# A change to a kernel

A Trainium2 kernel in Tile. Each change is traced through the code before it is run; then its result is given, and at the end why.

## The inputs

The reference program's inputs, by name, type and shape:

~~~text
L0_attn_x: float32 [2, 1024, 512]
L0_attn_Wq: float32 [512, 512]
L0_attn_bq: float32 [512]
L0_attn_Bq: float32 [16, 512]
L0_attn_Aq: float32 [512, 16]
L0_attn_Wk: float32 [512, 512]
L0_attn_bk: float32 [512]
L0_attn_Bk: float32 [16, 512]
L0_attn_Ak: float32 [512, 16]
L0_attn_Wv: float32 [512, 512]
L0_attn_bv: float32 [512]
L0_attn_Bv: float32 [16, 512]
L0_attn_Av: float32 [512, 16]
L0_attn_Wo: float32 [512, 512]
L0_attn_bo: float32 [512]
L0_attn_Bo: float32 [16, 512]
L0_attn_Ao: float32 [512, 16]
L0_ffn_Wg: float32 [512, 8]
L0_ffn_W1: float32 [8, 512, 704]
L0_ffn_W3: float32 [8, 512, 704]
L0_ffn_W2: float32 [8, 704, 512]
L0_ffn_sw1: float32 [512, 704]
L0_ffn_sw3: float32 [512, 704]
L0_ffn_sw2: float32 [704, 512]
~~~

## The kernel

This version passes the check below. Parts that the changes do not touch are left out, as marked.

~~~python
# ... lines 1 to 4 stand in the diff
from concourse.masks import make_identity
from concourse._compat import with_exitstack
F32 = mybir.dt.float32
F32R = mybir.dt.float32r
I32 = mybir.dt.int32
AF = mybir.ActivationFunctionType
ALU = mybir.AluOpType
AX = mybir.AxisListType
PSUM = bass.MemoryType.PSUM
DRAM = bass.MemoryType.DRAM
P = 128
B, L, D = 2, 1024, 512
T = B * L
NH, HD = 16, 32
NG = 4
KC = D // P
R = 16
LORA = 0.5
# ... lines 23 to 30 stand in the diff
@with_exitstack
def kernel_body(
    ctx, tc, xT, x, wT, bqk, bvo, lB, lAT, wg, w13, w2, s13, s2, out
):
    nc = tc.nc
    pe, act, dve, pool, sp = nc.tensor, nc.scalar, nc.vector, nc.gpsimd, nc.sync
    def f(ap):
        return ap.bitcast(F32)
    const = ctx.enter_context(tc.tile_pool(name="const", bufs=1, side="left"))
# ... lines 40 to 45 stand in the diff
    pool.memset(ones32, 1.0)
# ... lines 47 to 54 stand in the diff
    Qs = [stk.tile([98, 4, 512], F32R, name=f"qs{i}") for i in range(3)]
    for k_ in Ks:
        pool.memset(f(k_[96:98, :, :]), -1.0)
    qk_d = {}
    for w in range(2):
        for b in range(B):
            for g in range(NG):
                for hl in range(2):
                    qk_d[w, b, g, hl] = dram.tile([P, L], F32, name=f"qkd{w}{b}{g}{hl}")
    v_d = [dram.tile([L, D], F32, name=f"vd{b}") for b in range(B)]
    def load_k(g):
        kt = Ks[g % 2]
        for blk, hl in ((0, 0), (1, 1), (2, 0)):
            sp.dma_start(
                out=f(kt[32 * blk : 32 * blk + 32]),
                in_=qk_d[1, g // NG, g % NG, hl].rearrange("(h p) t -> p h t", p=32),
            )
    def load_q(u):
        g, qb = u // 2, u % 2
        for blk, hl in ((0, 0), (1, 0), (2, 1)):
            sp.dma_start(
                out=f(Qs[u % 3][32 * blk : 32 * blk + 32]),
                in_=qk_d[0, g // NG, g % NG, hl].rearrange("(h p) t -> p h t", p=32)[
# ... lines 78 to 87 stand in the diff
        sp.dma_start(out=lA_sb, in_=lAT)
        wh = [wp.tile([P, KC, D], F32R, name=f"wh{i}") for i in range(3)] + [wo_h]
        wl = [wp.tile([P, KC, D], F32R, name=f"wl{i}") for i in range(3)] + [wo_l]
        bv_bc = wp.tile([P, D], F32, name="bv_bc")
# ... lines 92 to 98 stand in the diff
        def prep_w(i, raws):
            for k in range(KC):
                lp = ps.tile([P, D], F32, name=f"lp{i}{k}", tag="ps")
                pe.matmul(
                    lp, lB_sb[:, i, k * P : k * P + P], lA_sb[:, i, :], start=True, stop=True
                )
                dve.scalar_tensor_tensor(raws[k], lp, LORA, raws[k], ALU.mult, ALU.add)
                act.copy(wh[i][:, k, :], raws[k])
                dve.tensor_tensor(wl[i][:, k, :], raws[k], f(wh[i][:, k, :]), ALU.subtract)
# ... lines 108 to 114 stand in the diff
                act.copy(hi, raw)
                dve.tensor_tensor(lo, raw, f(hi), ALU.subtract)
                res.append((hi, lo))
            return res
        def proj_qk(tb, xs, w, g):
            b, c0 = tb // 2, (tb % 2) * 512
            o = ps.tile([P, 512], F32, name=f"o{tb}{w}{g}", tag="ps")
            n = 0
            for k in range(KC):
                hi, lo = xs[k]
                a = wh[w][:, k, g * P : g * P + P]
                c = wl[w][:, k, g * P : g * P + P]
# ... lines 127 to 132 stand in the diff
            act.activation(oh, o, AF.Identity, bias=bias)
            dve.scalar_tensor_tensor(ol, o, bias, f(oh), ALU.add, ALU.subtract)
            sp.dma_start(out=qk_d[w, b, g, 0][:, c0 : c0 + 512], in_=f(oh))
            sp.dma_start(out=qk_d[w, b, g, 1][:, c0 : c0 + 512], in_=f(ol))
        def proj_v(tb, xs, t4):
            o = ps.tile([P, 512], F32, name=f"v{tb}{t4}", tag="ps")
            n = 0
            for k in range(KC):
                hi, lo = (z[:, t4 * P : t4 * P + P] for z in xs[k])
# ... lines 142 to 151 stand in the diff
        xs = load_x(0)
# ... lines 153 to 160 stand in the diff
                prep_w(2, load_w(2))
            for t4 in range(4):
                proj_v(tb, xs, t4)
            if tb == 0:
                prep_w(3, load_w(3))
            if tb < 3:
                xs = load_x(tb + 1)
            if tb == 1:
                load_k(0)
                load_q(0)
# ... lines 171 to 245 stand in the diff
            for pr in range(2):
                sb = big.tile([P, 2, 512], F32, name=f"st{t}_{pr}", tag="st")
                for j in range(2):
                    h = pr * 2 + j
                    pe.matmul(
                        sb[:, j, :],
                        Ks[g % 2][:, h, kc * P : kc * P + P],
                        Qs[u % 3][:, h, :],
# ... lines 254 to 263 stand in the diff
            if kc == 0:
                avs[u] = avp.tile([P, 512], F32, name=f"av{u}", tag="av")
            for h in range(4):
                pe.matmul(
                    avs[u][32 * h : 32 * h + 32, :],
                    vts[g][:, kc, 32 * h : 32 * h + 32],
                    pts[t, h // 2][:, h % 2, :],
                    start=kc == 0,
                    stop=kc == 7,
# ... lines 273 to 287 stand in the diff
            parts.append(lambda h: accs[u, h // 2][:, h % 2, :])
            for i, pf in enumerate(parts):
                for h in range(4):
                    pe.matmul(
                        sm[32 * h : 32 * h + 32, :],
                        ones32,
                        pf(h),
                        start=i == 0,
                        stop=i == len(parts) - 1,
# ... lines 297 to 303 stand in the diff
            dve.tensor_tensor(at_l[:, g % NG, cs], avt, f(at_h[:, g % NG, cs]), ALU.subtract)
        def load_v(g):
            vts[g] = ap.tile([P, 8, P], F32, name=f"vt{g}", tag="vt", bufs=2)
            sp.dma_start(
                out=vts[g],
                in_=v_d[g // NG].rearrange("(c p) d -> p c d", p=P)[
                    :, :, (g % NG) * P : (g % NG) * P + P
                ],
            )
        def load_res(b):
            for i in range(8):
                r0 = b * L + i * P
                sp.dma_start(out=x1[b][:, i, 0:D], in_=x[r0 : r0 + P, :])
                pool.tensor_tensor(x1[b][:, i, 0:D], x1[b][:, i, 0:D], bo_bc, ALU.add)
        def oproj(b, i):
            o = one.tile([P, 512], F32, name=f"op{b}{i}", tag="one")
            n = 0
            for k in range(KC):
                hi = at_h[:, k, i * P : i * P + P]
                lo = at_l[:, k, i * P : i * P + P]
                for lhs, rhs in ((hi, wo_h), (lo, wo_h), (hi, wo_l)):
                    pe.matmul(o, lhs, rhs[:, k, :], start=n == 0, stop=n == 11)
                    n += 1
            row = x1[b][:, i, 0:D]
            dve.tensor_tensor(row, o, row, ALU.add)
# ... lines 329 to 336 stand in the diff
                if u >= 1 and u + 2 < NU:
                    load_q(u + 2)
                if u % 2 == 0 and 2 <= u and u // 2 + 1 < B * NG:
                    load_k(u // 2 + 1)
                if u % 2 == 0 and u // 2 + 1 < B * NG:
                    load_v(u // 2 + 1)
                if u % 8 == 5:
# ... lines 344 to 404 stand in the diff
        nw = 1 if c == 5 else 2
        for j in range(nw):
            n = 0
            for k in range(KC):
                ws = [wt[:, q, (k * nw + j) * P : (k * nw + j) * P + P] for q in range(2)]
                for lhs, rhs in ((ws[0], xt[0]), (ws[0], xt[1]), (ws[1], xt[0])):
                    pe.matmul(
                        hp[:, j * 256 : j * 256 + 256], lhs, rhs[:, k, :],
                        start=n == 0, stop=n == 11,
                    )
                    n += 1
        hs = fr.tile([P, 2, 256], F32R, name=f"hs{e}_{blk}_{c}", tag="hs", bufs=7)
        sl = fr.tile([P, 256], F32, name=f"sl{e}_{blk}_{c}", tag="sl", bufs=2)
        if c < 5:
            act.activation(sl, hp[:, 0:256], AF.Silu)
            dve.tensor_tensor(sl, hp[:, 256:512], sl, ALU.mult)
            act.copy(hs[:, 0, :], sl)
            dve.tensor_tensor(hs[:, 1, :], sl, f(hs[:, 0, :]), ALU.subtract)
        else:
            act.activation(sl[64:128], hp[0:64, 0:256], AF.Silu)
            dve.tensor_tensor(sl[64:128], hp[64:128, 0:256], sl[64:128], ALU.mult)
            act.copy(hs[0:64, 0, :], sl[64:128])
            act.copy(hs[64:128, 1, :], sl[64:128])
            dve.tensor_tensor(
                hs[64:128, 0, :], sl[64:128], f(hs[64:128, 1, :]), ALU.subtract
            )
        return hs
    def ffn2(e, blk, hss, half):
        o = bank(f"y{e}_{blk}_{half}", "y", 2)
        cs = slice(half * P, half * P + P)
        n = 0
        for c in range(6):
            hs, wt = hss[c], wchunk[e, 6 + c]
            if c < 5:
                mm = (
                    (hs[:, 0, cs], wt[:, 0, :]),
                    (hs[:, 1, cs], wt[:, 0, :]),
                    (hs[:, 0, cs], wt[:, 1, :]),
                )
            else:
                mm = ((hs[:, 0, cs], wt[:, 0, :]), (hs[0:64, 0, cs], wt[0:64, 1, :]))
            for lhs, rhs in mm:
# ... lines 447 to 506 stand in the diff
        def t2(nm):
            return fl.tile([P, NT], F32, name=nm)
        def t1(nm):
            return fl.tile([P, E], F32, name=nm)
        def bc(a):
            return a.rearrange("p (t o) -> p t o", o=1).to_broadcast([P, NT, E])
        tt = dve.tensor_tensor
        mx, sm, gate = t2("mx"), t2("rsum"), t2("gate")
        dve.tensor_reduce(mx, lg, AX.X, ALU.max)
        ex = t3("ex")
        tt(ex, lg, bc(mx), ALU.subtract)
        act.activation(ex, ex, AF.Exp)
        dve.tensor_reduce(sm, ex, AX.X, ALU.add)
        dve.reciprocal(gate, sm)
        oh, fv = t3("oh"), t2("fv")
        tt(oh, lg, bc(mx), ALU.is_equal)
        tt(oh, oh, efirst, ALU.mult)
# ... lines 524 to 529 stand in the diff
            pe.matmul(pt_[:, : n * w], onesq, src, start=True, stop=True)
            a = fl.tile([P, n, w], F32, name=f"sca{nm}")
            c = fl.tile([P, n, w], F32, name=f"scb{nm}")
            dve.tensor_copy(a, pt_[:, : n * w].rearrange("p (t e) -> p t e", e=w))
            sh = 1
            while sh < n:
                dve.tensor_copy(c[:, :sh, :], a[:, :sh, :])
                tt(c[:, sh:, :], a[:, sh:, :], a[:, : n - sh, :], ALU.add)
                a, c = c, a
                sh *= 2
            piv = pi[:, : n * w].rearrange("p (t e) -> p t e", e=w)
            dve.tensor_copy(dst[:, 0:1, :], piv[:, 0:1, :])
# ... lines 542 to 548 stand in the diff
        dve.tensor_scalar(keep, ps1, float(CAP), None, ALU.is_le)
        tt(oh, oh, erow, ALU.mult)
        dve.tensor_reduce(flat, oh, AX.X, ALU.add)
        tt(flat, flat, ps1, ALU.add)
        for b in range(B):
            tt(
                x1[b][:, :, D : D + 1],
                gate[:, b * 8 : b * 8 + 8].rearrange("p (t o) -> p t o", o=1),
                keep[:, b * 8 : b * 8 + 8].rearrange("p (t o) -> p t o", o=1),
                ALU.mult,
# ... lines 559 to 565 stand in the diff
        dve.tensor_scalar(filled, tot[:, NT - 1, :], float(CAP), None, ALU.min)
        ca, cb = t1("ca"), t1("cb")
        dve.memset(ca[:, 0:1], 0.0)
        dve.tensor_scalar(ca[:, 1:], filled[:, : E - 1], -1.0, float(CAP), ALU.mult, ALU.add)
        sh = 1
        while sh < E:
            dve.tensor_copy(cb[:, :sh], ca[:, :sh])
            tt(cb[:, sh:], ca[:, sh:], ca[:, : E - sh], ALU.add)
# ... lines 574 to 576 left out
        tt(
            ge, bc(rank),
            ca.rearrange("p (o e) -> p o e", o=1).to_broadcast([P, NT, E]), ALU.is_gt,
        )
        tt(
            ge, ge,
            filled.rearrange("p (o e) -> p o e", o=1).to_broadcast([P, NT, E]), ALU.mult,
        )
        ds_ = t2("dslot")
        dve.tensor_reduce(ds_, ge, AX.X, ALU.add)
        tt(ds_, ds_, rank, ALU.add)
        tt(flat, flat, ds_, ALU.subtract)
        tt(flat, flat, keep, ALU.mult)
        tt(flat, flat, ds_, ALU.add)
        dve.tensor_scalar(slot_i, flat, -1.0, None, ALU.add)
        for i in range(NT):
            pool.indirect_dma_start(
                out=xd_d,
                out_offset=bass.IndirectOffsetOnAxis(ap=slot_i[:, i : i + 1], axis=0),
# ... lines 596 to 614 stand in the diff
                out_offset=bass.IndirectOffsetOnAxis(ap=slot_i[:, i : i + 1], axis=0),
# ... lines 616 to 682 stand in the diff
    import concourse.bacc as bacc
    from concourse.bass_utils import run_bass_kernel_spmd
    g = lambda n: np.asarray(inputs[n])
    a = lambda n: g("L0_attn_" + n)
    m = lambda n: g("L0_ffn_" + n)
    def pack13(w1, w3):
        w1 = w1.reshape(KC, P, H).transpose(1, 0, 2)
        w3 = w3.reshape(KC, P, H).transpose(1, 0, 2)
        cs = []
        for c in range(6):
            s = slice(c * P, min(c * P + P, H))
            cs.append(np.concatenate([w1[:, :, s], w3[:, :, s]], axis=2).reshape(P, -1))
        return np.concatenate(cs, axis=1)
    def pack2(w):
        cs = [w[c * P : c * P + P] for c in range(5)]
        cs.append(np.concatenate([w[640:], w[640:]], axis=0))
        return np.concatenate(cs, axis=1)
    x = a("x").reshape(T, D)
    arrays = {
        "xT": x.reshape(4, 512, KC, P).transpose(0, 2, 3, 1),
        "x": x,
        "wT": np.stack([a("W" + n).T.reshape(KC, P, D) for n in "qkvo"]),
# ... lines 705 to 729 left out
~~~

## The check

Each version is built for the chip and then run in the instruction-level simulator with its race detector on. The run must end, and the outputs must be finite and agree with the reference within bounds. A version can fail by a data race, a semaphore race, a deadlock, NaN or inf, wrong values, a read of memory that it has not written, or a refusal by the build. The simulator fills memory that was never written with NaN and refuses most reads of bytes that still belong to an earlier tile. Tile gives a tile its slot at its first write; tiles of one tag take their slots in the order in which the code first writes them, while other ready work may be reordered; a deadlock over slots is found when the kernel is built. The race detector takes semaphore waits and drains, with what follows from them, as order. Queue order serves between TensorE's matmuls and transposes, except in the row-tile case below; on another engine it does not order a compute instruction's write after an earlier compute instruction's read, whatever the distance. It also counts as data races, when nothing orders them, two engines on one PSUM bank and 32-partition quadrant, reads included; two matmuls from different row tiles of one tiling mode into one bank and quadrant; and two Pool instructions in which different Q7 cores both read or both write the same 16 partitions, the cores being counted from each operand's start partition. A wait on an engine's compute instruction covers its earlier compute instructions. Most reads of SBUF or PSUM bytes last written under another tensor's name are refused, padding included.

## Change 1, to the kernel above

~~~diff
--- before.py
+++ after.py
@@ -1,4 +1,5 @@
 from contextlib import ExitStack
+from itertools import cycle
 import concourse.bass as bass
 import concourse.tile as tile
 from concourse import mybir
@@ -23,8 +24,21 @@
 SCALE = HD ** -0.5
 E, CAP, H = 8, 256, 704
 EPS = 1e-5
+RSEED = 0x5F3759DF - 0x400000 + 0x40000000
 NT = T // P
 LEAD = 11
+PTB = 11
+MAN1 = {mybir.EngineType.PE}
+MAN3 = {mybir.EngineType.PE}
+DIRECT = (3, 7)
+FIN = 1
+NRM = 7
+XTB = 5
+RB = 2
+BTB = 4
+AHEAD = 5
+W2_AT = {2: (0, 1), 3: (2,), 4: (3,), 5: (4, 5)}
+MPJ, MPP = 0, 3
 W13 = 5 * 1024 + 512
 W2W = 6 * 512
 XW = D + 2
@@ -40,6 +54,8 @@
     dram = ctx.enter_context(tc.tile_pool(name="dram", bufs=1, space=DRAM))
     x1p0 = ctx.enter_context(tc.tile_pool(name="x1p0", bufs=1, side="left"))
     x1a = x1p0.tile([P, 8, XW], F32, name="x1a")
+    x1p1 = ctx.enter_context(tc.tile_pool(name="x1p1", bufs=1, side="right"))
+    x1b = x1p1.tile([P, 8, XW], F32, name="x1b")
     ident = const.tile([P, P], F32, name="ident")
     make_identity(nc, ident)
     ones32 = const.tile([P, 32], F32, name="ones32")
@@ -47,8 +63,12 @@
     bqk_sb = const.tile([P, 8], F32, name="bqk_sb")
     bo_bc = const.tile([P, D], F32, name="bo_bc")
     att_left = ExitStack()
-    wop = att_left.enter_context(tc.tile_pool(name="wop", bufs=1, side="left"))
     stk = att_left.enter_context(tc.tile_pool(name="stk", bufs=1, side="left"))
+    mp_ = att_left.enter_context(tc.tile_pool(name="mp_", bufs=2, side="left"))
+    att_right = ExitStack()
+    wop = att_right.enter_context(tc.tile_pool(name="wop", bufs=1, side="right"))
+    one_ps = ExitStack()
+    one = one_ps.enter_context(tc.tile_pool(name="one", bufs=3, space=PSUM))
     wo_h = wop.tile([P, KC, D], F32R, name="wo_h")
     wo_l = wop.tile([P, KC, D], F32R, name="wo_l")
     Ks = [stk.tile([98, 4, 1024], F32R, name=f"ks{i}") for i in range(2)]
@@ -78,10 +98,55 @@
                     :, :, qb * 512 : qb * 512 + 512
                 ],
             )
-    with ExitStack() as ph1:
+    NU = B * NG * 2
+    mts, pts, avs, accs, vts = {}, {}, {}, {}, {}
+    def s1_step(s, part=None):
+        u, j = s // 8, s % 8
+        g = u // 2
+        if j == 0 and part in (None, 0):
+            mts[u] = mp_.tile([P, 32], F32, name=f"mt{u}", tag="mt", bufs=2)
+        h = j // 2
+        for qt in (2 * (j % 2), 2 * (j % 2) + 1):
+            for kh in range(2):
+                if part not in (None, 2 * (qt % 2) + kh):
+                    continue
+                s1 = one.tile([P, 512], F32, name=f"s1_{u}_{h}_{qt}_{kh}", tag="one")
+                pe.matmul(
+                    s1,
+                    Qs[u % 3][0:96, h, qt * P : qt * P + P],
+                    Ks[g % 2][0:96, h, kh * 512 : kh * 512 + 512],
+                    start=True,
+                    stop=True,
+                )
+                c = (h * 4 + qt) * 2 + kh
+                dve.tensor_reduce(mts[u][:, c : c + 1], s1, AX.X, ALU.max)
+        if j == MPJ and part in (None, MPP) and u:
+            finish_max(u - 1)
+    def finish_max(u):
+        m2 = mp_.tile([P, 16], F32, name=f"m2_{u}", tag="m2", bufs=2)
+        dve.tensor_reduce(
+            m2, mts[u].rearrange("p (a b) -> p a b", b=2), AX.X, ALU.max
+        )
+        mp = one.tile([P, 512], F32, name=f"mp{u}", tag="one")
+        pe.transpose(mp[0:16, 0:P], m2, ident)
+        mh = mp_.tile([16, P], F32R, name=f"mh{u}", tag="mh", bufs=2)
+        ml = mp_.tile([16, P], F32R, name=f"ml{u}", tag="ml", bufs=2)
+        act.copy(mh, mp[0:16, 0:P])
+        dve.tensor_tensor(ml, mp[0:16, 0:P], f(mh), ALU.subtract)
+        for i, m_ in enumerate((mh, ml)):
+            sp.dma_start(
+                out=f(Qs[u % 3][96 + i : 97 + i, :, :]).rearrange(
+                    "o h (q t) -> o (h q) t", t=P
+                ),
+                in_=f(m_),
+            )
+    with ExitStack() as ph1, tc.manual_schedule(engines=MAN1):
         wp = ph1.enter_context(tc.tile_pool(name="wp", bufs=1, side="right"))
         sg = ph1.enter_context(tc.tile_pool(name="sg", bufs=2, side="right"))
-        ps = ph1.enter_context(tc.tile_pool(name="ps1", bufs=6, space=PSUM))
+        ps = ph1.enter_context(tc.tile_pool(name="ps1", bufs=5, space=PSUM))
+        wraw_s = cycle([x1b[:, i, 0:D] for i in range(8)])
+        xraw_s = cycle([x1a[:, i, 0:D] for i in range(4)])
+        vv_s = cycle([x1a[:, i, 0:D] for i in range(4, 8)])
         lB_sb = wp.tile([R, 4, D], F32, name="lB_sb")
         lA_sb = wp.tile([R, 4, D], F32, name="lA_sb")
         sp.dma_start(out=lB_sb, in_=lB)
@@ -92,7 +157,7 @@
         def load_w(i):
             raws = []
             for k in range(KC):
-                raw = sg.tile([P, D], F32, name=f"wraw{i}{k}", tag="wraw", bufs=4)
+                raw = next(wraw_s)
                 sp.dma_start(out=raw, in_=wT[i, k])
                 raws.append(raw)
             return raws
@@ -108,7 +173,7 @@
         def load_x(tb):
             res = []
             for k in range(KC):
-                raw = sg.tile([P, 512], F32, name=f"xraw{tb}{k}", tag="xraw", bufs=3)
+                raw = next(xraw_s)
                 sp.dma_start(out=raw, in_=xT[tb, k])
                 hi = sg.tile([P, 512], F32R, name=f"xh{tb}{k}", tag="xh", bufs=6)
                 lo = sg.tile([P, 512], F32R, name=f"xl{tb}{k}", tag="xl", bufs=6)
@@ -127,6 +192,8 @@
                 for lhs, rhs in ((a, hi), (a, lo), (c, hi)):
                     pe.matmul(o, lhs, rhs, start=n == 0, stop=n == 11)
                     n += 1
+                    if n % 6 == 0:
+                        pre_s1(tb)
             bias = bqk_sb[:, w * 4 + g : w * 4 + g + 1]
             oh = sg.tile([P, 512], F32R, name=f"oh{tb}{w}{g}", tag="oh")
             ol = sg.tile([P, 512], F32R, name=f"ol{tb}{w}{g}", tag="ol")
@@ -142,10 +209,19 @@
                 for lhs, rhs in ((hi, wh[2]), (lo, wh[2]), (hi, wl[2])):
                     pe.matmul(o, lhs, rhs[:, k, :], start=n == 0, stop=n == 11)
                     n += 1
-            vv = sg.tile([P, 512], F32, name=f"vv{tb}{t4}", tag="vv")
+                    if n % 6 == 0:
+                        pre_s1(tb)
+            vv = next(vv_s)
             dve.tensor_tensor(vv, o, bv_bc, ALU.add)
             r0 = (tb % 2) * 512 + t4 * P
             sp.dma_start(out=v_d[tb // 2][r0 : r0 + P, :], in_=vv)
+        pre = iter(range(2 * LEAD))
+        def pre_s1(tb):
+            if tb == 3:
+                for i in pre:
+                    for part in (2 * (i % 2), 2 * (i % 2) + 1):
+                        s1_step(i // 2, part)
+                    break
         r0 = load_w(0)
         sp.dma_start(out=bqk_sb, in_=bqk)
         prep_w(0, r0)
@@ -153,8 +229,8 @@
         prep_w(1, load_w(1))
         for tb in range(4):
             for g in range(NG):
-                proj_qk(tb, xs, 0, g)
-                proj_qk(tb, xs, 1, g)
+                for w in range(2):
+                    proj_qk(tb, xs, w, g)
             if tb == 0:
                 sp.dma_start(out=bv_bc, in_=bvo[0:1, :].partition_broadcast(P))
                 sp.dma_start(out=bo_bc, in_=bvo[1:2, :].partition_broadcast(P))
@@ -171,75 +247,145 @@
                 load_q(1)
                 load_k(1)
                 load_q(2)
-    x1p1 = ctx.enter_context(
-        tc.tile_pool(name="x1p1", bufs=1, side="right", reuse_waits="tile")
-    )
-    x1b = x1p1.tile([P, 8, XW], F32, name="x1b")
+    po, rt, xts = {}, {}, {}
+    NB = T // 256
+    def p3(nm, side):
+        return ctx.enter_context(tc.tile_pool(name=nm, bufs=1, side=side, reuse_waits="tile"))
+    def bank(nm, tag, bufs):
+        if po["ps"] is one:
+            tag, bufs = "one", 3
+        return po["ps"].tile([P, 512], F32, name=nm, tag=tag, bufs=bufs)
+    def new_xt(nm):
+        return (
+            po['flx'].tile([P, KC, 256], F32R, name=f"xth{nm}", tag="xth", bufs=XTB),
+            po['flx'].tile([P, KC, 256], F32R, name=f"xtl{nm}", tag="xtl", bufs=XTB),
+        )
+    def xpose(xt, half, row, nm):
+        tp = bank(f"tp{nm}_{half}", "tp", 2)
+        for k in range(KC):
+            pe.transpose(tp[:, k * P : k * P + P], row[:, k * P : k * P + P], ident)
+        cs = slice(half * P, half * P + P)
+        tv = tp.rearrange("p (k t) -> p k t", k=KC)
+        act.copy(xt[0][:, :, cs], tv)
+        dve.tensor_tensor(xt[1][:, :, cs], tv, f(xt[0][:, :, cs]), ALU.subtract)
+    def router_setup():
+        fl = po["fl"]
+        wgf = fl.tile([P, KC, E], F32, name="wgf")
+        sp.dma_start(out=wgf, in_=wg)
+        wgr = fl.tile([P, KC, 2, 2 * E], F32R, name="wgr")
+        pool.memset(f(wgr), 0.0)
+        act.copy(wgr[:, :, 0, 0:E], wgf)
+        dve.tensor_tensor(wgr[:, :, 0, E : 2 * E], wgf, f(wgr[:, :, 0, 0:E]), ALU.subtract)
+        act.copy(wgr[:, :, 1, 0:E], wgf)
+        fold = fl.tile([2 * E, E], F32, name="fold")
+        pool.memset(fold, 0.0)
+        for base in (0, -E):
+            pool.affine_select(
+                out=fold, in_=fold, compare_op=ALU.not_equal, fill=1.0,
+                base=base, pattern=[[-1, E]], channel_multiplier=1,
+            )
+        upper = fl.tile([P, P], F32, name="upper")
+        pool.memset(upper, 1.0)
+        pool.affine_select(
+            out=upper, in_=upper, compare_op=ALU.is_ge, fill=0.0,
+            base=0, pattern=[[1, P]], channel_multiplier=-1,
+        )
+        onesq = fl.tile([P, P], F32, name="onesq")
+        pool.memset(onesq, 1.0)
+        tokid = fl.tile([P, NT], I32, name="tokid")
+        pool.iota(tokid, pattern=[[P, NT]], base=0, channel_multiplier=1)
+        for b in range(B):
+            pool.tensor_copy(
+                x1[b][:, :, D + 1 : D + 2].bitcast(I32),
+                tokid[:, b * 8 : b * 8 + 8].rearrange("p (t o) -> p t o", o=1),
+            )
+        erow = fl.tile([P, NT, E], F32, name="erow")
+        efirst = fl.tile([P, NT, E], F32, name="efirst")
+        for e in range(E):
+            pool.memset(erow[:, :, e : e + 1], float(CAP * e))
+            pool.memset(efirst[:, :, e : e + 1], float(E - e))
+        lg = fl.tile([P, NT, E], F32, name="lg")
+        rt.update(wgr=wgr, fold=fold, upper=upper, onesq=onesq, erow=erow, efirst=efirst, lg=lg)
+    lss = {}
+    def logits_a(blk):
+        xt = xts[blk]
+        lp = bank(f"lg{blk}", "tp", 2)
+        n = 0
+        for k in range(KC):
+            for q in range(2):
+                pe.matmul(
+                    lp[0 : 2 * E, 0:256], rt["wgr"][:, k, q, :], xt[q][:, k, :],
+                    start=n == 0, stop=n == 7,
+                )
+                n += 1
+        lss[blk] = po["fl"].tile([2 * E, 256], F32, name=f"ls{blk}", tag="ls", bufs=2)
+        act.copy(lss[blk], lp[0 : 2 * E, 0:256])
+    def logits_b(blk):
+        lt = bank(f"lt{blk}", "tp", 2)
+        for hf in range(2):
+            pe.matmul(
+                lt[:, hf * E : hf * E + E], lss[blk][:, hf * P : hf * P + P], rt["fold"],
+                start=True, stop=True,
+            )
+        dve.tensor_copy(
+            rt["lg"][:, 2 * blk : 2 * blk + 2, :],
+            lt[:, 0 : 2 * E].rearrange("p (t e) -> p t e", e=E),
+        )
+    def prep_block(blk):
+        xts[blk] = new_xt(f"s{blk}")
+        for hf in range(2):
+            i = blk * 2 + hf
+            xpose(xts[blk], hf, x1[i // 8][:, i % 8, 0:D], f"s{blk}")
+    wchunk, wraw = {}, {}
+    def w13_load(e, c):
+        w = 512 if c == 5 else 1024
+        if e < 0:
+            raw = po["frw"].tile([P, 2, 512], F32, name=f"w13r{c}", tag="w13r", bufs=RB)
+        else:
+            n = (e * 6 + c) % 7
+            raw = x1[n // 4][:, n % 4 * 2 : n % 4 * 2 + 2, 0:D]
+        raw = raw[:, : w // 512, :]
+        src = s13 if e < 0 else w13[e]
+        sp.dma_start(
+            out=raw, in_=src[:, c * 1024 : c * 1024 + w].rearrange("p (a b) -> p a b", b=512)
+        )
+        wraw[e, c] = raw
+    def w13_split(e, c):
+        raw = wraw[e, c]
+        hl = po["frw"].tile([P, 2, 2, 512], F32R, name=f"w13s{e}_{c}", tag="w13s", bufs=6)
+        hi, lo = (hl[:, q, : raw.shape[1], :] for q in range(2))
+        act.copy(hi, raw)
+        dve.tensor_tensor(lo, raw, f(hi), ALU.subtract)
+        wchunk[e, c] = hl.rearrange("p q a b -> p q (a b)")
     x1 = (x1a, x1b)
     def layer_norm(dst, src, small, nm):
-        st = small.tile([P, 6], F32, name=f"st{nm}", tag="lnst")
-        mv = small.tile([P, 2], F32, name=f"mv{nm}", tag="lnmv")
-        sc = small.tile([P, 4], F32, name=f"sc{nm}", tag="lnsc")
+        st = small.tile([P, 6], F32, name=f"st{nm}", tag="lnst", bufs=2)
+        mv = small.tile([P, 2], F32, name=f"mv{nm}", tag="lnmv", bufs=2)
+        sc = small.tile([P, 4], F32, name=f"sc{nm}", tag="lnsc", bufs=2)
         dve.bn_stats(st, src)
         dve.bn_aggr(mv, st)
-        v, hv, rs, q = (sc[:, i : i + 1] for i in range(4))
-        dve.tensor_scalar(v, mv[:, 1:2], EPS, None, ALU.add)
-        dve.tensor_scalar(hv, v, -0.5, None, ALU.mult)
-        dve.tensor_scalar(q.bitcast(I32), v.bitcast(I32), 1, None, ALU.logical_shift_right)
+        hv, rs, q = (sc[:, i : i + 1] for i in range(3))
+        dve.tensor_scalar(hv, mv[:, 1:2], -0.5, -0.5 * EPS, ALU.mult, ALU.add)
+        dve.tensor_scalar(q.bitcast(I32), hv.bitcast(I32), 1, None, ALU.logical_shift_right)
         dve.tensor_scalar(
-            rs.bitcast(I32), q.bitcast(I32), -1.0, float(0x5F3759DF), ALU.mult, ALU.add
+            rs.bitcast(I32), q.bitcast(I32), -1.0, float(RSEED), ALU.mult, ALU.add
         )
         for _ in range(3):
             dve.scalar_tensor_tensor(q, rs, hv, rs, ALU.mult, ALU.mult)
             dve.scalar_tensor_tensor(rs, q, 1.5, rs, ALU.add, ALU.mult)
         dve.tensor_scalar(dst, src, mv[:, 0:1], rs, ALU.subtract, ALU.mult)
-    with ExitStack() as ph2:
+    ph2 = ExitStack()
+    with ph2, tc.manual_schedule(engines={mybir.EngineType.PE}):
+        ptp = att_left.enter_context(
+            tc.tile_pool(name="ptp", bufs=PTB, side="left", reuse_waits="tile")
+        )
         ap = ph2.enter_context(
             tc.tile_pool(name="ap", bufs=1, side="right", reuse_waits="tile")
         )
         big = ph2.enter_context(tc.tile_pool(name="big", bufs=2, space=PSUM, reuse_waits="tile"))
-        one = ph2.enter_context(tc.tile_pool(name="one", bufs=3, space=PSUM, reuse_waits="tile"))
         avp = ph2.enter_context(tc.tile_pool(name="avp", bufs=1, space=PSUM, reuse_waits="tile"))
         at_h = ap.tile([P, NG, L], F32R, name="at_h")
         at_l = ap.tile([P, NG, L], F32R, name="at_l")
-        NU = B * NG * 2
-        mts, pts, avs, accs, vts = {}, {}, {}, {}, {}
-        def s1_step(s):
-            u, j = s // 8, s % 8
-            g = u // 2
-            if j == 0:
-                mts[u] = ap.tile([P, 32], F32, name=f"mt{u}", tag="mt", bufs=2)
-            h = j // 2
-            for qt in (2 * (j % 2), 2 * (j % 2) + 1):
-                for kh in range(2):
-                    s1 = one.tile([P, 512], F32, name=f"s1_{u}_{h}_{qt}_{kh}", tag="one")
-                    pe.matmul(
-                        s1,
-                        Qs[u % 3][0:96, h, qt * P : qt * P + P],
-                        Ks[g % 2][0:96, h, kh * 512 : kh * 512 + 512],
-                        start=True,
-                        stop=True,
-                    )
-                    c = (h * 4 + qt) * 2 + kh
-                    dve.tensor_reduce(mts[u][:, c : c + 1], s1, AX.X, ALU.max)
-            if j == 7:
-                m2 = ap.tile([P, 16], F32, name=f"m2_{u}", tag="m2", bufs=2)
-                dve.tensor_reduce(
-                    m2, mts[u].rearrange("p (a b) -> p a b", b=2), AX.X, ALU.max
-                )
-                mp = one.tile([P, 512], F32, name=f"mp{u}", tag="one")
-                pe.transpose(mp[0:16, 0:P], m2, ident)
-                mh = ap.tile([16, P], F32R, name=f"mh{u}", tag="mh", bufs=2)
-                ml = ap.tile([16, P], F32R, name=f"ml{u}", tag="ml", bufs=2)
-                act.copy(mh, mp[0:16, 0:P])
-                dve.tensor_tensor(ml, mp[0:16, 0:P], f(mh), ALU.subtract)
-                for i, m_ in enumerate((mh, ml)):
-                    sp.dma_start(
-                        out=f(Qs[u % 3][96 + i : 97 + i, :, :]).rearrange(
-                            "o h (q t) -> o (h q) t", t=P
-                        ),
-                        in_=f(m_),
-                    )
         def st_step(t):
             u, kc = t // 8, t % 8
             g = u // 2
@@ -254,10 +400,13 @@
                         start=True,
                         stop=True,
                     )
-                pt = ap.tile([P, 2, 512], F32, name=f"pt{t}_{pr}", tag="pt", bufs=7)
+                pt = ptp.tile([P, 2, 512], F32, name=f"pt{t}_{pr}", tag="pt")
                 act.activation(pt, sb, AF.Exp, scale=SCALE)
                 pts[t, pr] = pt
-        DIRECT = (3, 7)
+                if t + LEAD < NS:
+                    s1_step(t + LEAD, pr)
+                elif t + LEAD == NS and pr:
+                    finish_max(NU - 1)
         def av_step(t):
             u, kc = t // 8, t % 8
             g = u // 2
@@ -273,15 +422,14 @@
                     skip_group_check=True,
                 )
             for pr in range(2):
-                if kc == 1:
-                    acc = ap.tile([P, 2, 512], F32, name=f"acc{u}_{pr}", tag="acc", bufs=3)
-                    pool.tensor_tensor(acc, pts[t - 1, pr], pts[t, pr], ALU.add)
-                    accs[u, pr] = acc
-                elif kc > 1 and kc not in DIRECT:
-                    pool.tensor_tensor(accs[u, pr], accs[u, pr], pts[t, pr], ALU.add)
+                if kc == 0:
+                    accs[u, pr] = pts[t, pr]
+                elif kc not in DIRECT:
+                    eng = dve if u == NU - 1 else pool
+                    eng.tensor_tensor(accs[u, pr], accs[u, pr], pts[t, pr], ALU.add)
+        fin = {}
         def finish(u):
-            g, qb = u // 2, u % 2
-            avt = ap.tile([P, 512], F32, name=f"avt{u}", tag="avt", bufs=1)
+            avt = ap.tile([P, 512], F32, name=f"avt{u}", tag="avt", bufs=2)
             act.copy(avt, avs[u])
             sm = one.tile([P, 512], F32, name=f"sm{u}", tag="one")
             parts = [lambda h, k_=k_: pts[u * 8 + k_, h // 2][:, h % 2, :] for k_ in DIRECT]
@@ -297,7 +445,24 @@
                         skip_group_check=True,
                     )
             rc = ap.tile([P, 512], F32, name=f"rc{u}", tag="rc", bufs=1)
-            dve.reciprocal(rc, sm)
+            act.copy(rc, sm)
+            sd = dram.tile([4, 512], F32, name=f"sd{u}")
+            rd = dram.tile([4, 512], F32, name=f"rd{u}")
+            sp.dma_start(out=sd, in_=rc[0:P:32, :])
+            r16 = ap.tile([P, 16], F32, name=f"r16_{u}", tag="r16", bufs=1)
+            sp.dma_start(out=r16, in_=sd.rearrange("h (j c) -> (h j) c", c=16))
+            dve.reciprocal(r16, r16)
+            sp.dma_start(out=rd.rearrange("h (j c) -> (h j) c", c=16), in_=r16)
+            rc = ap.tile([P, 512], F32, name=f"rb{u}", tag="rb", bufs=1)
+            for h in range(4):
+                sp.dma_start(
+                    out=rc[32 * h : 32 * h + 32, :],
+                    in_=rd[h : h + 1, :].partition_broadcast(32),
+                )
+            fin[u] = (avt, rc)
+        def normalize(u):
+            g, qb = u // 2, u % 2
+            avt, rc = fin[u]
             dve.tensor_tensor(avt, avt, rc, ALU.mult)
             cs = slice(qb * 512, qb * 512 + 512)
             act.copy(at_h[:, g % NG, cs], avt)
@@ -329,8 +494,6 @@
             layer_norm(row, row, ap, f"a{b}{i}")
         NS = NU * 8
         load_v(0)
-        for s in range(LEAD):
-            s1_step(s)
         for t in range(NS):
             u, k = t // 8, t % 8
             if k == 0:
@@ -344,61 +507,67 @@
                     load_res(u // 8)
             st_step(t)
             if t + LEAD < NS:
-                s1_step(t + LEAD)
+                s1_step(t + LEAD, 2)
             if t:
                 av_step(t - 1)
-            if k == 2 and u:
+            if t + LEAD < NS:
+                s1_step(t + LEAD, 3)
+            if k == FIN and u:
                 finish(u - 1)
-            if k >= 3 and u in (8, 9):
-                i = (u - 8) * 4 + k - 3
-                if k < 7:
-                    oproj(0, i)
-            if k >= 4 and u == NU - 1:
-                oproj(1, k - 4)
+            if k == NRM and u:
+                normalize(u - 1)
+            if u in (9, 10) and k < 4:
+                oproj(0, (u - 9) * 4 + k)
         av_step(NS - 1)
+        for i in range(4):
+            oproj(1, i)
         finish(NU - 1)
+        att_left.close()
+        po.update(frw=p3("frw", "left"), flx=p3("flx", "left"), fl=p3("fl", "left"), ps=one)
+        router_setup()
+        for c in range(6):
+            w13_load(-1, c)
+        for c in range(2):
+            w13_split(-1, c)
+        for blk in range(4):
+            prep_block(blk)
+            if blk:
+                logits_a(blk - 1)
+                if blk > 1:
+                    logits_b(blk - 2)
+        normalize(NU - 1)
         for i in range(4, 8):
+            w13_split(-1, i - 2)
             oproj(1, i)
-    att_left.close()
+            if i == 4:
+                logits_a(3)
+                logits_b(2)
+        logits_b(3)
+    att_right.close()
+    one_ps.close()
+    fr = p3("fr", "right")
+    ps = ctx.enter_context(tc.tile_pool(name="ps3", bufs=1, space=PSUM, reuse_waits="tile"))
+    po["ps"] = ps
+    fl = po["fl"]
+    lg, upper, onesq, erow, efirst = (rt[n] for n in ("lg", "upper", "onesq", "erow", "efirst"))
+    slot_i = const.tile([P, NT], I32, name="slot_i")
     xd_d = dram.tile([T, XW], F32, name="xd_d")
     bs_d = dram.tile([T, D], F32, name="bs_d")
-    fl = ctx.enter_context(tc.tile_pool(name="fl", bufs=1, side="left", reuse_waits="tile"))
-    fr = ctx.enter_context(tc.tile_pool(name="fr", bufs=1, side="right", reuse_waits="tile"))
-    ps = ctx.enter_context(tc.tile_pool(name="ps3", bufs=1, space=PSUM, reuse_waits="tile"))
-    def bank(nm, tag, bufs):
-        return ps.tile([P, 512], F32, name=nm, tag=tag, bufs=bufs)
-    slot_i = fl.tile([P, NT], I32, name="slot_i")
-    wchunk = {}
-    def w13_chunk(e, c):
-        w = 512 if c == 5 else 1024
-        src = s13 if e < 0 else w13[e]
-        raw = fr.tile([P, 1024], F32, name=f"w13r{e}_{c}", tag="w13r", bufs=2)
-        sp.dma_start(out=raw[:, :w], in_=src[:, c * 1024 : c * 1024 + w])
-        hl = fr.tile([P, 2, 1024], F32R, name=f"w13s{e}_{c}", tag="w13s", bufs=6)
-        act.copy(hl[:, 0, :w], raw[:, :w])
-        dve.tensor_tensor(hl[:, 1, :w], raw[:, :w], f(hl[:, 0, :w]), ALU.subtract)
-        wchunk[e, c] = hl
-    def w2_chunk(e, c):
+    ctx.enter_context(tc.manual_schedule(engines=MAN3))
+    def w2_load(e, c):
+        if e < 0:
+            raw = fr.tile([P, 512], F32, name=f"w2r{c}", tag="bt", bufs=BTB)
+        else:
+            raw = fr.tile([P, 512], F32, name=f"w2r{e}_{c}", tag="w2r", bufs=4)
         src = s2 if e < 0 else w2[e]
-        raw = fr.tile([P, 512], F32, name=f"w2r{e}_{c}", tag="w2r", bufs=2)
         sp.dma_start(out=raw, in_=src[:, c * 512 : c * 512 + 512])
+        wraw[e, 6 + c] = raw
+    def w2_split(e, c):
+        raw = wraw[e, 6 + c]
         hl = fr.tile([P, 2, 512], F32R, name=f"w2s{e}_{c}", tag="w2s", bufs=6)
         act.copy(hl[:, 0, :], raw)
         pool.tensor_tensor(hl[:, 1, :], raw, f(hl[:, 0, :]), ALU.subtract)
         wchunk[e, 6 + c] = hl
-    def new_xt(nm):
-        return (
-            fl.tile([P, KC, 256], F32R, name=f"xth{nm}", tag="xth", bufs=6),
-            fl.tile([P, KC, 256], F32R, name=f"xtl{nm}", tag="xtl", bufs=6),
-        )
-    def xpose(xt, half, row, nm):
-        tp = bank(f"tp{nm}_{half}", "tp", 2)
-        for k in range(KC):
-            pe.transpose(tp[:, k * P : k * P + P], row[:, k * P : k * P + P], ident)
-        cs = slice(half * P, half * P + P)
-        tv = tp.rearrange("p (k t) -> p k t", k=KC)
-        act.copy(xt[0][:, :, cs], tv)
-        dve.tensor_tensor(xt[1][:, :, cs], tv, f(xt[0][:, :, cs]), ALU.subtract)
     def ffn1(e, blk, xt, c):
         hp = bank(f"h{e}_{blk}_{c}", "hp", 3)
         wt = wchunk[e, c]
@@ -447,60 +616,6 @@
                 pe.matmul(o, lhs, rhs, start=n == 0, stop=n == 16)
                 n += 1
         return o
-    wgf = fl.tile([P, KC, E], F32, name="wgf")
-    sp.dma_start(out=wgf, in_=wg)
-    wgr = fl.tile([P, KC, 2, 2 * E], F32R, name="wgr")
-    pool.memset(f(wgr), 0.0)
-    act.copy(wgr[:, :, 0, 0:E], wgf)
-    dve.tensor_tensor(wgr[:, :, 0, E : 2 * E], wgf, f(wgr[:, :, 0, 0:E]), ALU.subtract)
-    act.copy(wgr[:, :, 1, 0:E], wgf)
-    fold = fl.tile([2 * E, E], F32, name="fold")
-    pool.memset(fold, 0.0)
-    for base in (0, -E):
-        pool.affine_select(
-            out=fold, in_=fold, compare_op=ALU.not_equal, fill=1.0,
-            base=base, pattern=[[-1, E]], channel_multiplier=1,
-        )
-    upper = fl.tile([P, P], F32, name="upper")
-    pool.memset(upper, 1.0)
-    pool.affine_select(
-        out=upper, in_=upper, compare_op=ALU.is_ge, fill=0.0,
-        base=0, pattern=[[1, P]], channel_multiplier=-1,
-    )
-    onesq = fl.tile([P, P], F32, name="onesq")
-    pool.memset(onesq, 1.0)
-    tokid = fl.tile([P, NT], I32, name="tokid")
-    pool.iota(tokid, pattern=[[P, NT]], base=0, channel_multiplier=1)
-    for b in range(B):
-        pool.tensor_copy(
-            x1[b][:, :, D + 1 : D + 2].bitcast(I32),
-            tokid[:, b * 8 : b * 8 + 8].rearrange("p (t o) -> p t o", o=1),
-        )
-    erow = fl.tile([P, NT, E], F32, name="erow")
-    efirst = fl.tile([P, NT, E], F32, name="efirst")
-    for e in range(E):
-        pool.memset(erow[:, :, e : e + 1], float(CAP * e))
-        pool.memset(efirst[:, :, e : e + 1], float(E - e))
-    lg = fl.tile([P, NT, E], F32, name="lg")
-    def logits(blk, xt):
-        lp = bank(f"lg{blk}", "tp", 2)
-        n = 0
-        for k in range(KC):
-            for q in range(2):
-                pe.matmul(lp[0 : 2 * E, 0:256], wgr[:, k, q, :], xt[q][:, k, :], start=n == 0, stop=n == 7)
-                n += 1
-        ls = fl.tile([2 * E, 256], F32, name=f"ls{blk}", tag="ls", bufs=2)
-        act.copy(ls, lp[0 : 2 * E, 0:256])
-        lt = bank(f"lt{blk}", "tp", 2)
-        for hf in range(2):
-            pe.matmul(
-                lt[:, hf * E : hf * E + E], ls[:, hf * P : hf * P + P], fold,
-                start=True, stop=True,
-            )
-        dve.tensor_copy(
-            lg[:, 2 * blk : 2 * blk + 2, :],
-            lt[:, 0 : 2 * E].rearrange("p (t e) -> p t e", e=E),
-        )
     def router():
         def t3(nm):
             return fl.tile([P, NT, E], F32, name=nm, tag="r3", bufs=5)
@@ -524,6 +639,7 @@
         dve.tensor_reduce(fv, oh, AX.X, ALU.max)
         tt(oh, efirst, bc(fv), ALU.is_equal)
         def prefix(dst, src, n, w, nm):
+            yield
             pi = bank(f"pi{nm}", "tp", 2)
             pe.matmul(pi[:, : n * w], upper, src, start=True, stop=True)
             pt_ = bank(f"pt{nm}", "tp", 2)
@@ -542,7 +658,7 @@
             tt(dst[:, 1:, :], piv[:, 1:, :], a[:, : n - 1, :], ALU.add)
             return a
         pos = t3("pos")
-        tot = prefix(pos, oh.rearrange("p t e -> p (t e)"), NT, E, "o")
+        tot = yield from prefix(pos, oh.rearrange("p t e -> p (t e)"), NT, E, "o")
         tt(pos, pos, oh, ALU.mult)
         ps1, keep, flat = t2("ps1"), t2("keep"), t2("flat")
         dve.tensor_reduce(ps1, pos, AX.X, ALU.add)
@@ -559,7 +675,7 @@
             )
         drop, rank = t2("drop"), t2("rank")
         dve.tensor_scalar(drop, keep, -1.0, 1.0, ALU.mult, ALU.add)
-        prefix(
+        yield from prefix(
             rank.rearrange("p (t o) -> p t o", o=1), drop, NT, 1, "d"
         )
         filled = t1("filled")
@@ -596,19 +712,11 @@
                 in_=x1[i // 8][:, i % 8, :],
                 in_offset=None,
             )
-    NB = T // 256
-    xts = {}
-    def prep_block(blk):
-        xts[blk] = new_xt(f"s{blk}")
-        for hf in range(2):
-            i = blk * 2 + hf
-            xpose(xts[blk], hf, x1[i // 8][:, i % 8, 0:D], f"s{blk}")
-        logits(blk, xts[blk])
     def shared_out(blk, hss):
         for hf in range(2):
             i = blk * 2 + hf
             o = ffn2(-1, blk, hss, hf)
-            bt = fr.tile([P, D], F32, name=f"bt{i}", tag="bt", bufs=3)
+            bt = fr.tile([P, D], F32, name=f"bt{i}", tag="bt", bufs=BTB)
             dve.tensor_tensor(bt, o, x1[i // 8][:, i % 8, 0:D], ALU.add)
             pool.indirect_dma_start(
                 out=bs_d,
@@ -616,67 +724,84 @@
                 in_=bt,
                 in_offset=None,
             )
-    exp_in = {}
-    def load_expert(e):
-        xt = new_xt(f"e{e}")
-        rows = []
+    xrows, xte = {}, {}
+    meta = fl.tile([P, 2 * E, 2], F32, name="meta")
+    def load_rows(e):
         for hf in range(2):
             r0 = e * CAP + hf * P
-            xd = fr.tile([P, XW], F32, name=f"xd{e}{hf}", tag="xd", bufs=4)
-            sp.dma_start(out=xd, in_=xd_d[r0 : r0 + P, :])
-            xpose(xt, hf, xd[:, 0:D], f"e{e}")
-            rows.append(xd)
-        exp_in[e] = (xt, rows)
+            xd = fr.tile([P, D], F32, name=f"xd{e}{hf}", tag="xd", bufs=4)
+            sp.dma_start(out=xd, in_=xd_d[r0 : r0 + P, 0:D])
+            xrows[e, hf] = xd
+    def prep_expert(e):
+        xte[e] = new_xt(f"e{e}")
+        for hf in range(2):
+            xpose(xte[e], hf, xrows[e, hf], f"e{e}")
     def expert_out(e, hss):
         for hf in range(2):
             r0 = e * CAP + hf * P
-            xd = exp_in[e][1][hf]
-            bt = fr.tile([P, D], F32, name=f"be{e}{hf}", tag="bt", bufs=3)
+            bt = fr.tile([P, D], F32, name=f"be{e}{hf}", tag="bt", bufs=BTB)
             sp.dma_start(out=bt, in_=bs_d[r0 : r0 + P, :])
             o = ffn2(e, 0, hss, hf)
-            dve.scalar_tensor_tensor(bt, o, xd[:, D : D + 1], bt, ALU.mult, ALU.add)
+            j = 2 * e + hf
+            dve.scalar_tensor_tensor(bt, o, meta[:, j, 0:1], bt, ALU.mult, ALU.add)
             layer_norm(bt, bt, fr, f"e{e}{hf}")
             pool.indirect_dma_start(
                 out=out,
                 out_offset=bass.IndirectOffsetOnAxis(
-                    ap=xd[:, D + 1 : D + 2].bitcast(I32), axis=0
+                    ap=meta[:, j, 1:2].bitcast(I32), axis=0
                 ),
                 in_=bt,
                 in_offset=None,
             )
     for c in range(6):
-        w13_chunk(-1, c)
-    for c in range(6):
-        w2_chunk(-1, c)
-    for blk in range(NB):
-        prep_block(blk)
-    router()
+        w2_load(-1, c)
+        w2_split(-1, c)
+    sched = {
+        (0, 1): [(prep_block, 4)],
+        (0, 3): [(logits_a, 4)], (0, 4): [(logits_b, 4)],
+        (1, 1): [(prep_block, 5)], (1, 3): [(logits_a, 5)], (1, 4): [(logits_b, 5)],
+        (2, 1): [(prep_block, 6)], (2, 3): [(logits_a, 6)], (2, 4): [(logits_b, 6)],
+        (3, 1): [(prep_block, 7)], (3, 3): [(logits_a, 7)], (3, 4): [(logits_b, 7)],
+    }
+    rout = router()
+    for key in ((3, 4), (4, 0), (4, 3)):
+        sched.setdefault(key, []).append((lambda _: next(rout, None), 0))
     pend = None
-    for blk in range(NB + E):
-        shared = blk < NB
-        e = -1 if shared else blk - NB
-        if blk == NB - 1:
-            load_expert(0)
-        if not shared and e + 1 < E:
-            load_expert(e + 1)
-        xt = xts[blk] if shared else exp_in[e][0]
+    for st in range(NB + E):
+        shared = st < NB
+        e = -1 if shared else st - NB
+        nxt = e + 1 if st >= NB - 1 else None
+        xt = xts[st] if shared else xte[e]
         hss = []
         for c in range(6):
-            hss.append(ffn1(e, blk if shared else 0, xt, c))
+            hss.append(ffn1(e, st if shared else 0, xt, c))
             if c == 1 and pend:
                 pend()
-            if blk >= NB - 1 and e + 1 < E:
-                w13_chunk(e + 1, c)
+            for fn, a_ in sched.get((st, c), ()):
+                fn(a_)
+            n = (st - NB + 1) * 6 + c
+            if 0 <= n + AHEAD < E * 6:
+                w13_load(*divmod(n + AHEAD, 6))
+            if nxt is not None and nxt < E:
+                if c == 0 and nxt + 1 < E:
+                    load_rows(nxt + 1)
+                if c == 3:
+                    prep_expert(nxt)
+                w13_split(nxt, c)
+            if not shared:
+                for q in W2_AT.get(c, ()):
+                    w2_split(e, q)
+                    if e * 6 + q + 4 < E * 6:
+                        w2_load(*divmod(e * 6 + q + 4, 6))
+        if st == NB - 3:
+            sp.dma_start(out=meta, in_=xd_d[:, D : D + 2].rearrange("(j p) c -> p j c", p=P))
+            load_rows(0)
+            for q in range(4):
+                w2_load(0, q)
         if shared:
-            pend = lambda blk=blk, hss=hss: shared_out(blk, hss)
+            pend = lambda st=st, hss=hss: shared_out(st, hss)
         else:
             pend = lambda e=e, hss=hss: expert_out(e, hss)
-        if blk >= NB - 1 and e + 1 < E:
-            p0 = pend
-            def pend(p0=p0, e=e):
-                p0()
-                for c in range(6):
-                    w2_chunk(e + 1, c)
     pend()
 def kernel(**inputs):
     import numpy as np
~~~

### Trace

1. The diff, hunk by hunk.
- Imports and constants: `cycle`, `PTB = 11`, `RSEED`, `FIN`, `NRM`, `XTB`, `RB`, `BTB`, `AHEAD`, `W2_AT`, `MPJ`/`MPP`.
- Pools: `x1b` is opened at the start on the right; `wop` moves right; `mp_` is new; `one` (3 PSUM banks) opens before `ps1`, which drops to 5 banks.
- `s1_step` moves out and splits into parts; `finish_max` is separate.
- Phase 1: raws and `vv` live in slices of `x1a`/`x1b`; `pre_s1` issues row-max matmuls during tb 3.
- `layer_norm`: the rsqrt seed works on `hv = -0.5*(var+EPS)`.
- Phase 2: PE order is manual; `ptp` has 11 slots; accumulation is in place in the kc 0 tile; the reciprocal goes through DRAM `sd`/`rd`; `normalize` is split off.
- Phase 3: router setup and blocks 0-3 are prepared early; the router becomes a generator; `sched` places the pieces; expert w13 raws use `x1`; `meta` is new.

2. PSUM banks. Phase 1: 5 + 3 = 8. Phase 2: `big` is 2 tiles of 2 banks, `avp` 1, `one` 3: 8. Phase 3: `one_ps.close()` precedes `ps3` (tp 2, hp 3, y 2 = 7). These fit.

3. SBUF in phase 1, in bytes per partition. Left: const 512+128+32+2048+64 = 2784, `x1a` 16448, `stk` 32768+24576 = 57344, `mp_` 256+128+1024+1024 = 2432; 79008 in all. Right: `x1b` 16448, `wop` 16384, `wp` 49152+2048+16384 = 67584, `sg` 24576+8192 = 32768; 133184. Sum 212192 against about 212,800. It fits by about 600 bytes. Phase 2: left 79008 + 45056 = 124064; right 16448+16384+49408 = 82240; sum 206304. It fits.

4. Are the row-max steps complete? `pre` has 22 entries; tb 3 calls `pre_s1` 8*2 + 4*2 = 24 times, so s = 0..10 get all four parts. Then t = 0 issues s = 11 parts 0, 1 in `st_step` and 2, 3 after. At t = 116 s = 127 ends, and t = 117 calls `finish_max(15)`, before u = 15 begins at t = 120. Middle: `finish_max(u-1)` falls at t = 8u-11, three steps before unit u-1 starts. The K and Q for units 0..2 are loaded at tb 1, after batch 0's projections. Closed by the counts.

5. Can the `pt` slots deadlock with PE in program order? At k = 1 of a unit the last unit holds kc 0, 3 and 7 until `finish`, 6 tiles; the new one holds kc 0 and 1, 4 tiles. That is 10 of 11. kc 6 needs only Pool and earlier PE work to be freed. At k = 2 `finish` has been issued, so 6 go. The single `av` bank: `avs[u]` is first written at k = 1 just before `finish(u-1)` issues `act.copy(avt, avs[u-1])`; that copy needs nothing from the blocked matmul, and ACT is not manual. No cycle.

6. Is `at_h` overwritten too soon? `normalize(8)` at u 9, k 7 writes columns 0:512 of group 0; `oproj(0, 0..3)` reads them at u 9, k 0..3. Columns 512:1024: `oproj(0, 4..7)` at u 10, k 0..3, `normalize(9)` at u 10, k 7. Batch 1: `oproj(1, 0..3)` needs u = 14, normalized at u 15, k 7. Closed.

7. Expert w13 raws in `x1`. Load 0 is issued at st 6, c 1, into `x1a` rows 0:2. Load 6 at st 7, c 1, takes `x1b` rows 4:6, whose last reader `shared_out(6)` runs as `pend()` earlier in that same c. Load 7 at st 7, c 2, reuses place 0, split at st 7, c 0. The last load is 47. Each place is free in code order.

8. w2: `w2_split(0, 0)` at st 8, c 2 follows `shared_out(7)` at st 8, c 1, so the six `w2s` tiles of the shared expert have been read. Closed by `if c == 1 and pend:`.

9. The moved router: who writes `slot_i` before its first read? The only printed writer is `dve.tensor_scalar(slot_i, flat, -1.0, None, ALU.add)`, near the end of `router`. That body is now a generator. `prefix` opens with `yield`, and there are two `yield from prefix(...)`. `sched` calls `next(rout, None)` at (3,4), (4,0) and (4,3).
- (3,4): runs up to the first `yield`, after `logits_b(7)`, which the list places ahead of it.
- (4,0): runs the first prefix and on to the second `yield`.
- (4,3): runs the second prefix, the slot arithmetic, the `slot_i` write and the dispatch into `xd_d`.
So `slot_i` is written at st 4, c 3.

10. The readers. `shared_out` scatters with `out=bs_d` and `out_offset=bass.IndirectOffsetOnAxis(ap=slot_i[:, i : i + 1], axis=0)`. Trips: st 0 leaves `pend = lambda st=st, hss=hss: shared_out(st, hss)`. At st 1, c 1, `pend()` calls `shared_out(0)` and issues scatters with `slot_i[:, 0:1]` and `slot_i[:, 1:2]`. At st 2 come columns 2, 3; at st 3 columns 4, 5; at st 4, c 1, columns 6, 7. All eight precede (4,3). Only `shared_out(4)`, at st 5, comes after the write.

11. Could anything make these early reads wait for the later write? The tile is `slot_i = const.tile([P, NT], I32, name="slot_i")`, created just before, with no memset or other printed write. Dependencies are traced in code order, so the later `tensor_scalar` becomes a write after those reads, held behind them; nothing turns a read into a wait for a write that comes after it in the code. PE being manual does not move the Pool scatters' place in the trace. Could an earlier tile have left usable bytes there? It is a different name, and `slot_i` shares its slot in const with no other tile; the bytes are unwritten.

12. Could the first scatter be deferred by `hss`? `hs` has 7 slots; st 1 makes its eighth only after `shared_out(0)`, so the code really does consume blocks one stage later. In the old code `router()` stood before the block loop, which ordered the write first; the generator removed that order for blocks 0..3.

13. Remaining places, briefly. `meta` and `load_rows(0)` are issued after st 5, after the dispatch at (4,3). `bs_d` reads in `expert_out` begin at st 9, c 1, after all shared scatters. In `layer_norm`, `hv`'s bits shifted right by one carry the sign as 0x40000000, which `RSEED` adds back, and the 0x400000 takes out the halving; the seed is meant to be the same. Pool's new operands are all in SBUF.

14. Weighing. The space and slot questions close, with phase 1 tight by about 600 bytes. The read of `slot_i` in `shared_out(0)` to `shared_out(3)` before its only write is certain on every schedule. It is an offset table, so unwritten contents would also be indices out of bounds. The tile has no slot until its first write, so the build itself may object or stall on it, but the fault is a read of memory never written. The forecast is that failure.

Verdict before the run: it reads memory that it has not written, or goes out of bounds (chance of passing: 4 in 100).

### Result

The version read memory that it had not written, or went out of bounds.

~~~text
RuntimeError: Attempt to read data for sbuf tensor slot_i_6198 (id: 599) accessed memory that's uninitialized
~~~

## Trying a fix

Steps 9 to 11 found this. The message's `slot_i_6198` is the `slot_i` tile that `shared_out(0)` to `shared_out(3)` read before `router` writes it. `bs_d` should be kept in token order and gathered by the token ids in `meta`, since `hs` cannot hold blocks back.

~~~diff
--- before.py
+++ after.py
@@ -719,10 +719,5 @@
             bt = fr.tile([P, D], F32, name=f"bt{i}", tag="bt", bufs=BTB)
             dve.tensor_tensor(bt, o, x1[i // 8][:, i % 8, 0:D], ALU.add)
-            pool.indirect_dma_start(
-                out=bs_d,
-                out_offset=bass.IndirectOffsetOnAxis(ap=slot_i[:, i : i + 1], axis=0),
-                in_=bt,
-                in_offset=None,
-            )
+            sp.dma_start(out=bs_d[i * P : i * P + P, :], in_=bt)
     xrows, xte = {}, {}
     meta = fl.tile([P, 2 * E, 2], F32, name="meta")
@@ -739,9 +734,15 @@
     def expert_out(e, hss):
         for hf in range(2):
-            r0 = e * CAP + hf * P
+            j = 2 * e + hf
             bt = fr.tile([P, D], F32, name=f"be{e}{hf}", tag="bt", bufs=BTB)
-            sp.dma_start(out=bt, in_=bs_d[r0 : r0 + P, :])
+            pool.indirect_dma_start(
+                out=bt,
+                out_offset=None,
+                in_=bs_d,
+                in_offset=bass.IndirectOffsetOnAxis(
+                    ap=meta[:, j, 1:2].bitcast(I32), axis=0
+                ),
+            )
             o = ffn2(e, 0, hss, hf)
-            j = 2 * e + hf
             dve.scalar_tensor_tensor(bt, o, meta[:, j, 0:1], bt, ALU.mult, ALU.add)
             layer_norm(bt, bt, fr, f"e{e}{hf}")
~~~

The only readers of `slot_i` left are the `xd_d` scatters behind its write. Token ids travel with the rows, so each gather takes the sum of the same token. `meta` is loaded after st 5, and all sixteen stores of `bs_d` precede the first gather at st 9. No tile is added. The risks are the gather form, not printed elsewhere, and a later fault in the rebuilt phases that the early stop hid. Chance of passing: 77 in 100.

The patched version passed the check.

The pass confirms that storing `bs_d` in token order and gathering by the ids in `meta` builds and gives right values; the patched version was not run on a chip. It cures the fault and keeps the generator and its placing. It gives up the plain load of `bs_d`: each expert tile now needs a Pool gather that waits for `meta` as well as the stores. The two hunks depend on each other and were tested only together.

## Why change 1 failed

The rule comes from the check: the bytes of an offset table may not be read before something writes them, and a tile used as an offset table is read by the scatter that takes it. Before the change, `router()` stood ahead of the block loop, so the table was complete before any `shared_out` used it.

A chip would be harmed as well: by the code, the scatters would take leftover bytes as row offsets, and the first eight row tiles would go to arbitrary places. Not run.

The trace in hindsight. Steps 9 and 10 decided it: the write falls at st 4, c 3, after the scatters of st 1 to st 4, c 1.

Step 10, "Only `shared_out(4)`, at st 5, comes after the write", is false: `shared_out(4)` to `shared_out(7)`, at st 5 to 8, all do.

Step 12, "st 1 makes its eighth only after `shared_out(0)`", is false: st 0 makes six `hs` tiles, and st 1 makes the seventh at c 0 and the eighth at c 1, where `hss.append(ffn1(...))` precedes `pend()`. The eighth tile's slot waits for `ffn2` to read the first tile. The verdict did not need this.

The result settles step 14's doubt whether the build would object or stall: the fault reported was an uninitialized read. The pass of the patched version bears out the step's finding that the space and slot questions close, for a version that leaves those pools as they were.

To carry over. When a routine that fills an offset table is split into a generator and spread over a loop, find the trip on which the table is written and compare it with every trip that reads the table, as a scatter or gather index or otherwise.
